# A change to a kernel

A Trainium2 kernel in Tile for eight cores. Each change is traced through the code before it is run; then its result is given, and at the end why.

## The inputs

From the reference program:

~~~python
kernel_name = 'mk_rec_standalone_d1_rec_r8_2bf238'
_drawn_inputs = setup_float32
def setup_float32(seed: int=0):
    np.random.seed(seed)
    _w = jnp.asarray
    def _rec_inputs():
        import jax
        import jax.numpy as jnp
        _rk = jax.random.key(0)
        r_behavior_emb = -0.000161372 + 0.999968 * jax.random.normal(jax.random.fold_in(_rk, 1), (512, 200, 128), jnp.float32)
        r_candidate_emb = 0.00222621 + 0.99962 * jax.random.normal(jax.random.fold_in(_rk, 2), (512, 128), jnp.float32)
        return (r_behavior_emb, r_candidate_emb)
    r_behavior_emb, r_candidate_emb = _rec_inputs()
    def _L0_rec_setup():
        import jax, jax.numpy as jnp
        import numpy as np
        B, S, E = (512, 200, 128)
        ATT_H, MLP_H = (128, 256)
        def _glorot(key, shape):
            fan_in, fan_out = (shape[0], shape[1])
            lim = np.sqrt(6.0 / (fan_in + fan_out)).astype(np.float32)
            return jax.random.uniform(key, shape, jnp.float32, -lim, lim)
        key = jax.random.key(0)
        ks = jax.random.split(key, 10)
        return {'behavior_emb': jax.random.normal(ks[0], (B, S, E), jnp.float32), 'candidate_emb': jax.random.normal(ks[1], (B, E), jnp.float32), 'fc1_w': _glorot(ks[2], (2 * E, ATT_H)), 'fc1_b': jnp.zeros((ATT_H,), jnp.float32), 'fc2_w': _glorot(ks[3], (ATT_H, 1)), 'fc2_b': jnp.zeros((1,), jnp.float32), 'mlp1_w': _glorot(ks[4], (2 * E, MLP_H)), 'mlp1_b': jnp.zeros((MLP_H,), jnp.float32), 'mlp2_w': _glorot(ks[5], (MLP_H, 1)), 'mlp2_b': jnp.zeros((1,), jnp.float32)}
    _L0_rec_all = _L0_rec_setup()
    _L0_rec_in = {k: v for k, v in _L0_rec_all.items() if k in ('fc1_w', 'fc1_b', 'fc2_w', 'fc2_b', 'mlp1_w', 'mlp1_b', 'mlp2_w', 'mlp2_b')}
    del _L0_rec_all
    return {'r_behavior_emb': r_behavior_emb, 'r_candidate_emb': r_candidate_emb, 'L0_rec_fc1_w': _L0_rec_in['fc1_w'], 'L0_rec_fc1_b': _L0_rec_in['fc1_b'], 'L0_rec_fc2_w': _L0_rec_in['fc2_w'], 'L0_rec_fc2_b': _L0_rec_in['fc2_b'], 'L0_rec_mlp1_w': _L0_rec_in['mlp1_w'], 'L0_rec_mlp1_b': _L0_rec_in['mlp1_b'], 'L0_rec_mlp2_w': _L0_rec_in['mlp2_w'], 'L0_rec_mlp2_b': _L0_rec_in['mlp2_b']}
def setup_float32(seed=0):
    import zlib
    import numpy as np
    out = dict(_drawn_inputs(seed))
    spreads = {'L0_rec_fc1_b': (0.0, 0.8), 'L0_rec_mlp1_b': (0.0, 0.1)}
    factors = {}
    for name, (base, spread) in spreads.items():
        noise = np.random.default_rng([zlib.crc32(name.encode()), seed]).standard_normal(out[name].shape)
        drawn = base * np.exp(spread * noise) if base else spread * noise
        out[name] = jnp.asarray(drawn.astype(out[name].dtype))
    for name, factor in factors.items():
        out[name] = (out[name] * factor).astype(out[name].dtype)
    return out
def setup_inputs():
    return {k: jnp.asarray(v).astype(jnp.bfloat16) for k, v in setup_float32(0).items()}
~~~

## The kernel

This version passes the check below.

~~~python
from contextlib import ExitStack
from concourse import mybir
F32 = mybir.dt.float32
BF16 = mybir.dt.bfloat16
ALU = mybir.AluOpType
ACTF = mybir.ActivationFunctionType
AX = mybir.AxisListType
ET = mybir.EngineType
NG = 4
NC_ = 25
NCP = 26
SPLITS = [[5, 6, 3, 5, 6], [8, 6, 6, 5], [7, 6, 7, 5], [6, 6, 4, 4, 4, 1]]
BATCHES = [(0,), (1,), (2,), (3,), (4,), (5,), (6,), (7, 8), (9, 10), (11, 12), (13, 14), (15, 16), (17, 18)]
TBANK = ['ph', 'ph', 'l', 'h', 'l', 'h', 'l', 'two', 'two', 'two', 'two', 'two', 'two']
COPY_SB = (3, 5, 7, 9, 11, 13, 15, 16, 17, 18)
LOADS = [[5, 6, 3, 5, 6], [8, 6, 6, 5], [13, 12], [9, 8, 8]]
TOGETHER = [(0,), (1,), (2,), (3,)]
WPOS = 2
POOL_A = (0, 2)
ORDER = (
    "T0 c0 T1 pcT F0 c1 cc pcc T2 neg T3 H0 c2 negx F1 c3 T4 H1 F2 T5 c4 S0 H2 T6 c5 F3 c6 F4 b3 S1 H4 T7 "
    "S2 F5 c7 H3 F6 b5 T8 H6 S3 c8 S4 F7 H5 F8 b7 T9 H8 s0 S6 c9 F9 H7 F10 m00 b9 m01 T10 H10 S7 c10 F11 "
    "m02 H9 F12 b11 T11 H12 S8 S5 c11 F13 H11 s1 F14 b13 m10 m03 m11 T12 H14 S10 e0 S12 F15 c12 A0 S9 m12 "
    "S11 b15 H13 F16 S14 m20 b16 H15 r0 F17 W0 m21 m13 b17 m22 F18 H16 S13 S15 V0 b18 m23 H17 e1 Z e2 H18 "
    "S16 A1 S17 r1 A2 B2 S18 K m30 R0 W1 m31 V1 m32 m33 r2 W2 e3 R1 V2 r3 A3 B3 C3 W3 R2 X3 Q0 D3 V3 R3 "
    "Q2 x0 Q3 y0 x1 l0 y1 g0 l1 g1 "
)
def input_shard_spec():
    ax = ("core_a", "core_b", "hbm")
    return {"r_behavior_emb": (ax, None, None), "r_candidate_emb": (ax, None)}
def kernel(tc, ins, outs):
    nc = tc.nc
    x = ins["r_behavior_emb"]
    cand = ins["r_candidate_emb"]
    fc1w, fc1b = ins["L0_rec_fc1_w"], ins["L0_rec_fc1_b"]
    fc2w = ins["L0_rec_fc2_w"]
    m1w, m1b = ins["L0_rec_mlp1_w"], ins["L0_rec_mlp1_b"]
    m2w, m2b = ins["L0_rec_mlp2_w"], ins["L0_rec_mlp2_b"]
    out = outs[0]
    xg = x[:, :, :].flatten().rearrange("(g p c e) -> g p c e", g=NG, p=128, c=NC_)
    sbs = []
    for g in range(NG):
        c0 = 0
        for n in SPLITS[g]:
            sbs.append((g, c0, n))
            c0 += n
    NS = len(sbs)
    with (
        tc.sbuf_pool(name="const", bufs=1) as cp,
        tc.sbuf_pool(name="xt", bufs=8) as xtp,
        tc.sbuf_pool(name="hr", bufs=18) as hrp,
        tc.sbuf_pool(name="hb", bufs=8) as hbp,
        tc.sbuf_pool(name="sm", bufs=4) as smp,
        tc.psum_pool(name="ph", bufs=2) as php,
        tc.psum_pool(name="ps", bufs=2) as psp,
        ExitStack() as two_banks,
        tc.manual_schedule(engines={ET.PE, ET.DVE, ET.Activation, ET.SP, ET.Pool}),
    ):
        xs = [cp.tile([128, NC_, 128], BF16, name=f"x{g}") for g in range(NG)]
        cnd = cp.tile([64, 128], BF16, name="cnd")
        wfc1 = cp.tile([128, 2, 128], BF16, name="wfc1")
        b1 = cp.tile([128, 1], BF16, name="b1")
        w2 = cp.tile([128, 1], BF16, name="w2")
        mb = cp.tile([128, 257], BF16, name="mb")
        mw2 = cp.tile([128, 2], BF16, name="mw2")
        wm1 = cp.tile([128, 2, 256], BF16, name="wm1")
        loads = []
        for g in range(NG):
            c0 = 0
            for n in LOADS[g]:
                loads.append((g, c0, n))
                c0 += n
        for i, (g, c0, n) in enumerate(loads):
            if i == WPOS:
                nc.sync.dma_start(out=wfc1[:], in_=fc1w[:, :].rearrange("(t e) h -> e t h", t=2))
            nc.sync.dma_start(out=xs[g][:, c0:c0 + n, :], in_=xg[g, :, c0:c0 + n, :])
        ones = cp.tile([128, 128], BF16, name="ones")
        ident = cp.tile([128, 128], BF16, name="ident")
        maskx = cp.tile([128, 16, NCP], BF16, name="maskx")
        nc.vector.memset(ones[:], 1.0)
        nc.vector.memset(ident[:], 0.0)
        nc.vector.memset(maskx[:], 1.0)
        nc.vector.memset(mb[:], 0.0)
        t1 = [cp.tile([128, 32], F32, name=f"t1_{k}") for k in range(NG)]
        Es = [cp.tile([128, NCP], BF16, name=f"E{k}") for k in range(NG)]
        for k in range(NG):
            nc.vector.memset(t1[k][:], 0.0)
            nc.vector.memset(Es[k][:], 0.0)
        nc.gpsimd.dma_start(out=cnd[:], in_=cand[:, :])
        nc.gpsimd.dma_start(out=b1[:], in_=fc1b[:].rearrange("(p o) -> p o", o=1))
        nc.gpsimd.affine_select(out=ident[:], in_=ident[:], pattern=[[-1, 128]], base=0, channel_multiplier=1,
                                compare_op=ALU.not_equal, fill=1.0)
        nc.gpsimd.dma_start(out=w2[:], in_=fc2w[:, :])
        nc.gpsimd.affine_select(out=maskx[:], in_=maskx[:], pattern=[[-8, 16], [0, NCP]], base=0, channel_multiplier=1,
                                compare_op=ALU.is_ge, fill=0.0)
        nc.gpsimd.affine_select(out=maskx[:], in_=maskx[:], pattern=[[8, 16], [0, NCP]], base=7, channel_multiplier=-1,
                                compare_op=ALU.is_ge, fill=0.0)
        def load_mlp():
            nc.gpsimd.dma_start(out=wm1[:], in_=m1w[:, :].rearrange("(t e) h -> e t h", t=2))
            nc.gpsimd.dma_start(out=mb[0:1, 0:256], in_=m1b[:].rearrange("(o f) -> o f", o=1))
            nc.gpsimd.dma_start(out=mw2[:], in_=m2w[:, :].rearrange("(t p) o -> p (t o)", p=128), allow_slow_non_contiguous=True)
            nc.gpsimd.dma_start(out=mb[0:1, 256:257], in_=m2b[:].rearrange("(p o) -> p o", o=1))
        warm = psp.tile([128, 512], F32, name="S")
        def warm_up(n):
            wmov = ones[:].rearrange("p (o f) -> p o f", o=1).broadcast_to([128, n, 128])
            nc.tensor.matmul(warm[:, :128 * n].rearrange("p (o f) -> p o f", o=n), ones[:], wmov, start=True, stop=True)
        for n in (4, 4, 4, 4, 2):
            warm_up(n)
        candT = cp.tile([128, 64], BF16, name="candT")
        negx = cp.tile([128, 64, 8], BF16, name="negx")
        negc = cp.tile([128, 64], F32, name="negc")
        XT, HR, SP = {}, {}, {}
        TP = {}
        open_pool = []
        def pool2(kind):
            if not open_pool or open_pool[-1][0] != kind:
                two_banks.close()
                open_pool.append((kind, two_banks.enter_context(tc.psum_pool(name=kind, bufs=1))))
            return open_pool[-1][1]
        def st_T(j):
            ks = BATCHES[j]
            chunks = [(sbs[k][0], sbs[k][1] + i) for k in ks for i in range(sbs[k][2])]
            bank = TBANK[j]
            if bank in ("l", "h"):
                pt = pool2("pxt").tile([128, 8, 128], BF16, name="lo" if bank == "l" else "hi")[:]
                for i, (g, c) in enumerate(chunks):
                    nc.tensor.transpose(pt[:, i, :], xs[g][:, c, :], ident[:])
                TP[j] = [pt.rearrange("p c (o r) -> p o c r", o=1)]
                return
            if bank == "lh":
                pt = [pool2("pxt").tile([128, 16, 64], BF16, name=nm)[:] for nm in ("lo", "hi")]
                TP[j] = [t.rearrange("p (o c) r -> p o c r", o=1) for t in pt]
            else:
                both = php.tile([128, 2, 16, 64], BF16, name="ph") if bank == "ph" else pool2("pxt2").tile([128, 2, 16, 64], BF16, name="both")
                pt = [both[:, 0], both[:, 1]]
                TP[j] = [both[:]]
            for i, (g, c) in enumerate(chunks):
                for h in range(2):
                    q = slice(64 * h, 64 * h + 64)
                    nc.tensor.transpose(pt[h][:, i, :], xs[g][q, c, :], ident[q, q])
        def st_c(j):
            ks = BATCHES[j]
            m = sum(sbs[k][2] for k in ks)
            xt = xtp.tile([128, 16, 128], BF16, name="xt")
            w = 128 // len(TP[j])
            for h, pt in enumerate(TP[j]):
                xo = xt[:, :m, w * h:w * h + w].rearrange("p c (o r) -> p o c r", o=pt.shape[1])
                nc.scalar.copy(xo.bitcast(F32), pt[:, :, :m, :].bitcast(F32))
            i = 0
            for k in ks:
                XT[k] = (xt, i)
                i += sbs[k][2]
        PH, HB = {}, {}
        def st_F(k):
            g, c0, n = sbs[k]
            ph = php.tile([128, 8, 128], F32, name="ph")
            for j in range(0, n, 4):
                m = min(4, n - j)
                nc.tensor.matmul(ph[:, j:j + m, :], wfc1[:, 0, :], XT[k][0][:, XT[k][1] + j:XT[k][1] + j + m, :], start=True, stop=True)
            PH[k] = ph
        def st_b(k):
            n = sbs[k][2]
            HB[k] = hbp.tile([128, 8, 128], BF16, name="hb")
            nc.scalar.copy(HB[k][:, :n, :], PH[k][:, :n, :])
        def st_H(k):
            g, c0, n = sbs[k]
            hr = HR[k] = hrp.tile([128, 8, 128], BF16, name="hr")
            if k in COPY_SB:
                nb = negx[:, 16 * g:16 * g + 16, :].rearrange("p (o b) q -> p o (b q)", o=1).broadcast_to([128, n, 128])
                nc.vector.tensor_tensor(hr[:, :n, :], HB[k][:, :n, :], nb, ALU.max)
            else:
                nb = negc[:, 16 * g:16 * g + 16].rearrange("p (o b q) -> p o b q", o=1, q=1).broadcast_to([128, n, 16, 8])
                nc.vector.tensor_tensor(hr[:, :n, :].rearrange("p c (b q) -> p c b q", q=8),
                                        PH[k][:, :n, :].rearrange("p c (b q) -> p c b q", q=8), nb, ALU.max)
        left = [len(s) for s in SPLITS]
        def st_S(k):
            g, c0, n = sbs[k]
            first = g not in SP
            if first:
                SP[g] = psp.tile([128, 512], F32, name="S")
            left[g] -= 1
            for j in range(n):
                nc.tensor.matmul(SP[g][:, c0 + j:c0 + j + 1], HR[k][:, j, :], w2[:], start=first and j == 0,
                                 stop=left[g] == 0 and j == n - 1, skip_group_check=True)
        def st_s(g):
            ssb = smp.tile([128, NC_], F32, name="ssb")
            nc.scalar.copy(ssb[:], SP[g][:, :NC_])
            SP[g] = ssb
        NM, R, MQ, M4, RF, A_ = {}, {}, {}, {}, {}, {}
        def lead(g):
            return next((c[-1], c.index(g)) for c in TOGETHER if g in c)
        def sm_0(g):
            k, i = lead(g)
            nc.vector.tensor_reduce(t1[k][:, i:i + 1], SP[g][:, :NC_], AX.X, ALU.max, negate=True)
        def sm_1(g):
            MQ[g] = smp.tile([128, 32], F32, name="t2")
            nc.vector.transpose(MQ[g][:], t1[g][:])
        def sm_2(g):
            M4[g] = smp.tile([128, 4], F32, name="m4")
            nc.vector.tensor_reduce(M4[g][:], MQ[g][:].rearrange("p (b q) -> p b q", q=8), AX.X, ALU.min)
        def sm_3(g):
            NM[g] = smp.tile([128, 32], F32, name="t4")
            nc.vector.transpose(NM[g][:], M4[g][:].rearrange("p (b q) -> p b q", q=1).broadcast_to([128, 4, 8]))
        def sm_e(g):
            k, i = lead(g)
            R[g] = smp.tile([128, 1], F32, name="r")
            nc.scalar.activation(Es[g][:, :NC_], SP[g][:, :NC_], ACTF.Exp, bias=NM[k][:, i:i + 1], accum_out=R[g][:])
        un = [cp.tile([128, 48], BF16, name="un0"), cp.tile([128, 16], BF16, name="un1")]
        def st_A(g):
            A_[g] = cp.tile([128, 16, NCP], BF16, name=f"A{g}")
            a_part(g, 0, (NCP, NCP, 13, 6)[g])
        def st_B(g):
            a_part(g, 6, 12) if g == NG - 1 else a_part(g, 13, NCP)
        def st_C(g):
            a_part(g, 12, NCP)
        def a_part(g, a, b):
            eng = nc.gpsimd if g in POOL_A else nc.vector
            eb = Es[g][:].rearrange("p (o c) -> p o c", o=1).broadcast_to([128, 16, NCP])
            eng.tensor_tensor(A_[g][:, :, a:b], eb[:, :, a:b], maskx[:, :, a:b], ALU.mult)
        def st_r(g):
            RF[g] = cp.tile([128, 16], BF16, name=f"rf{g}")
            if g in POOL_A:
                nc.gpsimd.tensor_scalar(RF[g][:], maskx[:, :, 0], R[g][:], None, ALU.mult)
            else:
                nc.scalar.activation(RF[g][:], maskx[:, :, 0], ACTF.Copy, scale=R[g][:])
        UB = {}
        def u_of(g):
            if g < 2:
                if "01" not in UB:
                    UB["01"] = pool2("pu").tile([128, 2, 64], F32, name="lo")
                t = UB["01"]
                return t[:, 0, 16 * g:16 * g + 16], t[:, 1, 16 * g:16 * g + 16]
            if g not in UB:
                UB[g] = pool2("pu").tile([128, 16], F32, name="hi")
            if g == 2:
                return UB[g][:, 0, 0:16], UB[g][:, 1, 0:16]
            return UB[g][:], SP[g][:, 32:48]
        def ws_pe(g, a, b):
            for c in range(a, b):
                nc.tensor.matmul(u_of(g)[0], xs[g][:, c, :], A_[g][:, :, c], start=(c == 0), stop=(c == NC_ - 1))
        def st_D(g):
            nc.tensor.matmul(u_of(g)[1], ones[:], RF[g][:], start=True, stop=True, skip_group_check=True)
        def st_W(g):
            ws_pe(g, 0, 13 if g < NG - 1 else 6)
        def st_X(g):
            ws_pe(g, 6, 12)
        def st_V(g):
            ws_pe(g, 13 if g < NG - 1 else 12, NC_)
            if g < NG - 1:
                st_D(g)
        rc = cp.tile([128, 64], F32, name="rc")
        def cols(g):
            return slice(0, 32) if g == 0 else slice(16 * g, 16 * g + 16)
        def st_R(g):
            nc.vector.reciprocal(rc[:, 16 * g:16 * g + 16], u_of(g)[1])
        def st_Q(g):
            nc.vector.tensor_tensor(un[0][:, cols(g)] if g < 3 else un[1][:], UB["01"][:, 0, 0:32] if g == 0 else u_of(g)[0], rc[:, cols(g)], ALU.mult)
        CC = {}
        def cand_op(o):
            if o == "pcT":
                CC["T"] = psp.tile([128, 64], BF16, name="S")
                nc.tensor.transpose(CC["T"][:], cnd[:], ident[:64, :64])
            elif o == "cc":
                nc.vector.tensor_copy(candT[:], CC["T"][:])
            elif o == "pcc":
                CC["c"] = psp.tile([128, 64], F32, name="S")
                nc.tensor.matmul(CC["c"][:], wfc1[:, 1, :], candT[:], start=True, stop=True)
            elif o == "neg":
                nc.vector.tensor_scalar(negc[:], CC["c"][:], b1[:], -1.0, ALU.add, ALU.mult)
            elif o == "negx":
                nc.gpsimd.tensor_copy(negx[:], negc[:].rearrange("p (b q) -> p b q", q=1).broadcast_to([128, 64, 8]))
                load_mlp()
        MLP = {}
        PART = [(0, 48), (48, 64)]
        def st_Z(_):
            pa = php.tile([128, 2, 512], F32, name="ph")
            pb = php.tile([128, 2, 512], F32, name="ph")
            MLP["pz"] = [pa[:, 0, 0:96].rearrange("p (t b) -> p t b", t=2), pb[:, 0, 0:32].rearrange("p (t b) -> p t b", t=2)]
            MLP["pl"] = [pa[0:1, 1, 0:48], pb[0:1, 0, 64:80]]
            UB[2] = pb[:, 1, 0:128].rearrange("p (t b) -> p t b", t=2)
            MLP["z"] = [cp.tile([128, 2, b - a], BF16, name=f"z{a}") for a, b in PART]
            MLP["lg"] = cp.tile([1, 64], BF16, name="lg")
            for i, (a, b) in enumerate(PART):
                one = ones[:, 0:b - a]
                for t in range(2):
                    p = MLP["pz"][i][:, t, :]
                    nc.tensor.matmul(p, wm1[:, 1, 128 * t:128 * t + 128], candT[:, a:b], start=t == 0, stop=False, skip_group_check=True)
                    nc.tensor.matmul(p, mb[:, 128 * t:128 * t + 128], one, start=False, stop=False, skip_group_check=True)
        def st_K(_):
            for i, (a, b) in enumerate(PART):
                nc.tensor.matmul(MLP["pl"][i], mb[:, 256:257], ones[:, 0:b - a], start=i == 0, stop=False, skip_group_check=True)
        def st_x(i):
            a, b = PART[i]
            for t in range(2):
                nc.tensor.matmul(MLP["pz"][i][:, t, :], wm1[:, 0, 128 * t:128 * t + 128], un[i][:], start=False, stop=True, skip_group_check=True)
        def st_y(i):
            nc.scalar.activation(MLP["z"][i][:], MLP["pz"][i], ACTF.Relu)
        def st_l(i):
            for t in range(2):
                nc.tensor.matmul(MLP["pl"][i], mw2[:, t:t + 1], MLP["z"][i][:, t, :], start=False, stop=t == 1, skip_group_check=True)
        def st_g(i):
            a, b = PART[i]
            nc.scalar.copy(MLP["lg"][:, a:b], MLP["pl"][i])
        SM = [sm_0, sm_1, sm_2, sm_3]
        one_op = {"T": st_T, "c": st_c, "F": st_F, "b": st_b, "H": st_H, "S": st_S, "s": st_s, "e": sm_e, "A": st_A, "B": st_B, "C": st_C, "X": st_X, "r": st_r, "D": st_D,
                  "W": st_W, "V": st_V, "R": st_R, "Z": st_Z, "K": st_K, "Q": st_Q,
                  "x": st_x, "y": st_y, "l": st_l, "g": st_g}
        for o in ORDER.split():
            if o in ("pcT", "cc", "pcc", "neg", "negx"):
                cand_op(o)
            elif o[0] == "m":
                SM[int(o[2])](int(o[1]))
            else:
                one_op[o[0]](int(o[1:] or 0))
        lg = MLP["lg"]
        every = cp.tile([1, 8, 64], BF16, name="every")
        with tc.collective(replica_groups=[list(range(8))], shared_outs=[every[:]], sems=1) as cc:
            (recv,) = cc.sems
            inc = cc.remote_dma_broadcast_einops(every[:], lg[:], remote_sem=recv, repeat="R p f -> S p R f")
            cc.wait_inc(recv, inc, acquire=[every[:]])
        nc.sync.dma_start(out=out[:].rearrange("(o f) -> o f", o=1), in_=every[:].rearrange("p r f -> p (r f)"))
~~~

## The check

Each version is built for the chip and then run in the instruction-level simulator with its race detector on. The run must end, and the outputs must be finite and agree with the reference within bounds. A version can fail by a data race, a semaphore race, a deadlock, NaN or inf, wrong values, a read of memory that it has not written, or a refusal by the build. The simulator fills memory that was never written with NaN and refuses most reads of bytes that still belong to an earlier tile. Tile gives a tile its slot at its first write; tiles of one tag take their slots in the order in which the code first writes them, while other ready work may be reordered; a deadlock over slots is found when the kernel is built.

## Change 1, to the kernel above

~~~diff
--- before.py
+++ after.py
@@ -22,8 +22,8 @@
     "S2 F5 c7 H3 F6 b5 T8 H6 S3 c8 S4 F7 H5 F8 b7 T9 H8 s0 S6 c9 F9 H7 F10 m00 b9 m01 T10 H10 S7 c10 F11 "
     "m02 H9 F12 b11 T11 H12 S8 S5 c11 F13 H11 s1 F14 b13 m10 m03 m11 T12 H14 S10 e0 S12 F15 c12 A0 S9 m12 "
     "S11 b15 H13 F16 S14 m20 b16 H15 r0 F17 W0 m21 m13 b17 m22 F18 H16 S13 S15 V0 b18 m23 H17 e1 Z e2 H18 "
-    "S16 A1 S17 r1 A2 B2 S18 K m30 R0 W1 m31 V1 m32 m33 r2 W2 e3 R1 V2 r3 A3 B3 C3 W3 R2 X3 Q0 D3 V3 R3 "
-    "Q2 x0 Q3 y0 x1 l0 y1 g0 l1 g1 "
+    "S16 A1 S17 r1 A2 B2 S18 K m30 W1 m31 V1 m32 m33 r2 W2 R1 e3 V2 r3 A3 B3 C3 R2 W3 R0 X3 R3 D3 V3 Q3 "
+    "Q0 Q2 x1 x0 y1 y0 l1 l0 g1 g0 "
 )
 def input_shard_spec():
     ax = ("core_a", "core_b", "hbm")
~~~

### Trace

1. The diff has one hunk, which rewrites the last two lines of `ORDER`. R0 moves from before W1 to after W3. R1 moves from after e3 to before it. R2 moves ahead of W3. Q0 moves to after Q3. R3 moves from after `D3 V3` to before D3. Q3 moves ahead of Q0 and Q2. The tail becomes `x1 x0 y1 y0 l1 l0 g1 g0`. Buffers touched: `rc`, `un`, `UB`, `SP[3]`, `pz`, `pl`, `z`, `lg`. No shape, tag or semaphore line changes.

2. R0 late: does its source survive? `st_R(0)` reads `u_of(0)[1]`, which is `UB["01"][:, 1, 0:16]`, fp32 columns 64 to 79 of the `lo` tile. D0 inside V0 writes it. Between V0 and R0, W1 and V1 write columns 16 to 31 (u) and D1 writes columns 80 to 95. Their `start=True` matmuls clear written-bits over the bank but leave data, as the Trainium skill says of `first_mm`. No accumulation into group 0 follows. R0 reads valid sums.

3. R1 early: D1 ends V1, and V1 stands before `r2 W2 R1`. R2: D2 ends V2, and V2 stands before `r3 A3 B3 C3 R2`. Both reads follow their writers in traced order.

4. Q0 late: it takes `cols(0)` = `slice(0, 32)`, so it needs `rc[:, 0:32]`, from R0 and R1, and `UB["01"][:, 0, 0:32]`, from W0/V0 and W1/V1. All precede Q0. Q2 needs `rc[:, 32:48]` from R2 and `UB[2][:, 0, 0:16]`; also satisfied.

5. R3: who writes its source before it? The new order is `W3 R0 X3 R3 D3 V3 Q3`. For g=3, `u_of` returns `UB[g][:], SP[g][:, 32:48]`, so `nc.vector.reciprocal(rc[:, 48:64], SP[3][:, 32:48])` is traced at R3. The writer meant for it is D3: `nc.tensor.matmul(u_of(g)[1], ones[:], RF[g][:], ...)`, traced one operation later. `st_V` calls `st_D` only `if g < NG - 1`, so no other D3 exists.

6. Could the score matmuls fill those columns? `SPLITS` gives 5+4+4 = 13 sub-blocks before g=3, so k runs 13 to 18. `st_S` writes column `c0 + j`. k=13: c0=0, columns 0 to 5. Middle, k=15: c0=12, columns 12 to 15. Last, k=18: c0=24, column 24. Columns 25 to 511 of `SP[3]` stay unwritten; 32 to 47 lie among them. The start flag clears bits over the bank, not bytes.

7. What lies in those bytes? Tag `S` has two slots; first writes come in the order warm, `CC["T"]`, `CC["c"]`, SP[0], SP[1], SP[2], SP[3]. With alternating slots SP[3] takes warm's, whose matmuls with n=4 filled all 512 columns. In the other slot, `CC["c"]` filled columns 0 to 63. In either case columns 32 to 47 hold an older tile's data, not SP[3]'s.

8. Can Tile put D3 ahead of R3? Dependencies follow traced accesses, so the later D3 becomes a write after R3's read; nothing makes R3 wait for D3. The read is therefore of bytes not yet owned by a write of this tile, whatever the timing.

9. Is there a cycle that stops the build first? DVE runs R2, R0, R3, Q3, Q0, Q2; PE runs W3, X3, D3, V3, then x1 and x0. R2 waits for V2, earlier on PE. W3 waits for A3, X3 for B3, and V3 for C3, all earlier on DVE. D3 waits for R3 and r3; R3 waits only for earlier PE work. Q3 waits for V3. All edges point backwards in traced order, so no loop forms.

10. The tail: x1 reads `un[1]` from Q3 and x0 reads `un[0]` from Q0 and Q2; y, l and g follow per part. `pl[1]` relies on Z's start in pb's bank 0, long before, and K only adds with `start=False`. Swapping parts changes no group.

11. The deciding item is R3. Its read of `SP[3][:, 32:48]` precedes the only write on every schedule. If the stale value were let through, `rc[:, 48:64]` would be wrong, but the refused read comes first. The forecast is a failure by a read of another tile's leftover bytes.

Verdict before the run: it reads memory that it has not written, or goes out of bounds (chance of passing: 2 in 100).

### Result

The version read memory that it had not written, or went out of bounds.

~~~text
concourse.bass_interp.WorkerFailure: Worker process crashed during simulation: 1 (exit code 1), 2 (exit code 1), 3 (exit code 1), 4 (exit code 1), 5 (exit code 1), 6 (exit code 1), 7 (exit code 1), 8 (exit code 1)
Worker 1 raised RuntimeError: Attempt to read data for psum tensor S_605 (id: 37) accessed memory that's potentially conflicting with
- S_220 (line 266, id: 6)
(The other workers' errors are in this exception's `raised`, and on stderr.)
~~~

## Trying a fix

Steps 5 and 6 found this fault: S_605, the psum tensor with id 37, is `SP[3]`, read at R3, and S_220 (line 266, id 6) is the earlier tile. A repair must put D3 before R3; R0, R1 and R2 already follow theirs.

~~~diff
--- before.py
+++ after.py
@@ -23,5 +23,5 @@
     "m02 H9 F12 b11 T11 H12 S8 S5 c11 F13 H11 s1 F14 b13 m10 m03 m11 T12 H14 S10 e0 S12 F15 c12 A0 S9 m12 "
     "S11 b15 H13 F16 S14 m20 b16 H15 r0 F17 W0 m21 m13 b17 m22 F18 H16 S13 S15 V0 b18 m23 H17 e1 Z e2 H18 "
-    "S16 A1 S17 r1 A2 B2 S18 K m30 W1 m31 V1 m32 m33 r2 W2 R1 e3 V2 r3 A3 B3 C3 R2 W3 R0 X3 R3 D3 V3 Q3 "
+    "S16 A1 S17 r1 A2 B2 S18 K m30 W1 m31 V1 m32 m33 r2 W2 R1 e3 V2 r3 A3 B3 C3 R2 W3 R0 X3 D3 R3 V3 Q3 "
     "Q0 Q2 x1 x0 y1 y0 l1 l0 g1 g0 "
 )
~~~

D3 now writes `SP[3][:, 32:48]` before R3 reads it, and R3 still precedes V3, as the change wanted. R3 waits for D3, which waits for r3 and earlier PE work, so no cycle forms. V3 writes the separate `hi` tile. No tile or pool is added. The remaining risk is a second fault in the late R0 or in the swapped tail, but their sources and accumulation groups hold when recounted, which makes a pass very likely. Chance of passing: 95 in 100.

The patched version passed the check.

The run confirms that D3 ahead of R3 removes the refused read and that no second fault shows in the simulator; the patched version was not run on a chip. The patch cures the fault: R3 now waits for the matmul that writes its source. It gives up only the change's place for R3 ahead of D3. R3 could equally stand after V3, before Q3.

## Why change 1 failed

Outside loops and without a manual dependency, Tile makes a read wait for the write of its bytes only where the code traces the write first. Both operations come from `ORDER`: `st_V` calls `st_D` only `if g < NG - 1`, so group 3's sum depends on where D3 stands. Before the change, `D3 V3 R3` gave that order.

A chip would be harmed by the failing version: `rc[:, 48:64]` would hold reciprocals of stale values, and Q3 multiplies them into the vectors of the last 16 users of each core.

The trace in hindsight. Steps 5, 6 and 8 decided it: R3's source, the score columns 0 to 24, and no edge from the later D3. Step 7 is right that an older tile's bytes lie there, but false in part. In the first-write order that it gives, alternating slots put `warm` and `CC["c"]`, the first and third tiles, in the same slot as SP[3], the seventh. The other slot held `CC["T"]`, whose 64 BF16 columns cover only fp32 columns 0 to 31, and SP[0] and SP[2], whose scores fill columns 0 to 24, so "In either case" does not hold. Counted by the line numbers in the diff's header, the message's line is that of `CC["c"]`, which fits the shared slot. In step 9 the word "only" in "R3 waits only for earlier PE work" is too strong: e3 on the scalar engine reads SP[3] in the same bank, and Tile orders two engines' accesses to one bank of a tile. That edge points backwards too, so the step's conclusion stands. In step 10, "K only adds" is wrong for `pl[1]`: the start in Z leaves the written-bits of those columns clear, so K's matmul with `start=False` overwrites there, and only l1 adds. The step's conclusion still holds. The trace named no second fault, and the run of the patched version showed none.

To carry over. When a string of one-letter operations is reordered, look up for each moved read which operation writes its source for that index: here group 3's sum is written by a separate D3, not inside V3 as for groups 0 to 2.
